# Filler instructions after semaphore waits on the Pool and Vector engines, and a new pair of waits before the x1 reload

A Trainium2 kernel in raw Bass, reviewed for correctness before it was run.

## The reference

~~~python
import numpy as np
import jax
import jax.numpy as jnp
def _softmax(x, axis=-1):
    return jax.nn.softmax(x, axis=axis)
def _gelu(x):
    return jax.nn.gelu(x, approximate=True)
def _silu(x):
    return jax.nn.silu(x)
def _sigmoid(x):
    return jax.nn.sigmoid(x)
def _layernorm(x, axis=-1, eps=1e-05):
    m = jnp.mean(x, axis=axis, keepdims=True)
    v = jnp.var(x, axis=axis, keepdims=True)
    return (x - m) / jnp.sqrt(v + eps)
def _scatter_add(tgt, idx, src, axis=0):
    return tgt.at[idx].add(src)
def _segment_sum(src, seg, n):
    return jax.ops.segment_sum(src, seg, n)
kernel_name = 'mk_xattn_ffn_d1_seqx_r4_e65c50'
def setup_inputs(seed: int=0):
    np.random.seed(seed)
    _w = jnp.asarray
    def _rec_inputs():
        import jax
        import jax.numpy as jnp
        _rk = jax.random.key(seed)
        x = -0.000125 + 0.9999 * jax.random.normal(jax.random.fold_in(_rk, 1), (4, 512, 512), jnp.float32)
        _lenS = 512 - jax.random.randint(jax.random.fold_in(_rk, 7), (4,), 0, max(1, 512 // 4) + 1, jnp.int32)
        _lenS2 = 512 - jax.random.randint(jax.random.fold_in(_rk, 8), (4,), 0, max(1, 512 // 4) + 1, jnp.int32)
        fside_BxS2xS2_0 = -3.05549e-07 + 0.0199987 * jax.random.normal(jax.random.fold_in(_rk, 11), (4, 512, 512), jnp.float32)
        _ctx_1024P = jax.random.normal(jax.random.fold_in(_rk, 12), (4, 16, 256), jnp.float32)
        _ctx_1024c = jax.random.dirichlet(jax.random.fold_in(_rk, 512), 0.3 * jnp.ones((16,), jnp.float32), (4, 512))
        _ctx_1024t = jnp.einsum('bsk,bkd->bsd', _ctx_1024c, _ctx_1024P)
        _ctx_1024t = _ctx_1024t * jax.lax.rsqrt(jnp.mean(jnp.square(_ctx_1024t)) + 1e-12) * 0.953939
        ctx_1024 = 6.82029e-06 + 0.0200006 * (_ctx_1024t + 0.3 * jax.random.normal(jax.random.fold_in(_rk, 612), (4, 512, 256), jnp.float32))
        return (x, fside_BxS2xS2_0, ctx_1024)
    x, fside_BxS2xS2_0, ctx_1024 = _rec_inputs()
    def _L0_xattn_setup():
        import jax, jax.numpy as jnp
        import numpy as np
        EPS = 1e-06
        QMAX = 127.0
        def _smooth_quant_linear(x, w):
            amax_x = jnp.max(jnp.abs(x), axis=0)
            amax_w = jnp.max(jnp.abs(w), axis=0)
            s = jnp.sqrt(jnp.maximum(amax_x, EPS) / jnp.maximum(amax_w, EPS))
            s = jnp.maximum(s, EPS)
            xs = x / s
            ws = w * s
            x_scale = jnp.maximum(jnp.max(jnp.abs(xs), axis=-1, keepdims=True), EPS) / QMAX
            w_scale = jnp.maximum(jnp.max(jnp.abs(ws), axis=-1, keepdims=True), EPS) / QMAX
            x_q = jnp.clip(jnp.round(xs / x_scale), -QMAX, QMAX)
            w_q = jnp.clip(jnp.round(ws / w_scale), -QMAX, QMAX)
            return x_q @ w_q.T * x_scale * w_scale.T
        def _expert_forward(xe, guw, dw):
            h = _smooth_quant_linear(xe, guw)
            gate, up = jnp.split(h, 2, axis=-1)
            a = jax.nn.silu(gate) * up
            return _smooth_quant_linear(a, dw)
        key = jax.random.key(seed)
        k1, k2, k3 = jax.random.split(key, 3)
        E, T, D, I = (8, 512, 512, 256)
        x = jax.random.normal(k1, (E, T, D), dtype=jnp.float32)
        gate_up_weight = jax.random.normal(k2, (E, 2 * I, D), dtype=jnp.float32) * 0.02
        down_weight = jax.random.normal(k3, (E, D, I), dtype=jnp.float32) * 0.02
        return {'x': x, 'gate_up_weight': gate_up_weight, 'down_weight': down_weight}
    _L0_xattn_all = _L0_xattn_setup()
    _L0_xattn_in = {k: v for k, v in _L0_xattn_all.items() if k in ()}
    del _L0_xattn_all
    def _L0_ffn_setup():
        import jax, jax.numpy as jnp
        import numpy as np
        NUM_EXPERTS = 8
        EXPERTS_PER_TOK = 2
        key = jax.random.key(seed)
        k1, k2, k3, k4, k5 = jax.random.split(key, 5)
        B, T, D, F, E = (4, 256, 512, 256, NUM_EXPERTS)
        return {'x': jax.random.normal(k1, (B, T, D), dtype=jnp.float32), 'router_w': jax.random.normal(k2, (D, E), dtype=jnp.float32) * 0.02, 'gate_proj': jax.random.normal(k3, (E, D, F), dtype=jnp.float32) * 0.02, 'up_proj': jax.random.normal(k4, (E, D, F), dtype=jnp.float32) * 0.02, 'down_proj': jax.random.normal(k5, (E, F, D), dtype=jnp.float32) * 0.02}
    _L0_ffn_all = _L0_ffn_setup()
    _L0_ffn_in = {k: v for k, v in _L0_ffn_all.items() if k in ('router_w', 'gate_proj', 'up_proj', 'down_proj')}
    del _L0_ffn_all
    return {'x': x, 'fside_BxS2xS2_0': fside_BxS2xS2_0, 'ctx_1024': ctx_1024, 'L0_ffn_router_w': _L0_ffn_in['router_w'], 'L0_ffn_gate_proj': _L0_ffn_in['gate_proj'], 'L0_ffn_up_proj': _L0_ffn_in['up_proj'], 'L0_ffn_down_proj': _L0_ffn_in['down_proj']}
def reference(x, fside_BxS2xS2_0, ctx_1024, L0_ffn_router_w, L0_ffn_gate_proj, L0_ffn_up_proj, L0_ffn_down_proj):
    import jax
    import jax.numpy as jnp
    def _L0_xattn_ref(x, gate_up_weight, down_weight):
        import jax, jax.numpy as jnp
        import numpy as np
        EPS = 1e-06
        QMAX = 127.0
        def _smooth_quant_linear(x, w):
            amax_x = jnp.max(jnp.abs(x), axis=0)
            amax_w = jnp.max(jnp.abs(w), axis=0)
            s = jnp.sqrt(jnp.maximum(amax_x, EPS) / jnp.maximum(amax_w, EPS))
            s = jnp.maximum(s, EPS)
            xs = x / s
            ws = w * s
            x_scale = jnp.maximum(jnp.max(jnp.abs(xs), axis=-1, keepdims=True), EPS) / QMAX
            w_scale = jnp.maximum(jnp.max(jnp.abs(ws), axis=-1, keepdims=True), EPS) / QMAX
            x_q = jnp.clip(jnp.round(xs / x_scale), -QMAX, QMAX)
            w_q = jnp.clip(jnp.round(ws / w_scale), -QMAX, QMAX)
            return x_q @ w_q.T * x_scale * w_scale.T
        def _expert_forward(xe, guw, dw):
            h = _smooth_quant_linear(xe, guw)
            gate, up = jnp.split(h, 2, axis=-1)
            a = jax.nn.silu(gate) * up
            return _smooth_quant_linear(a, dw)
        return jax.vmap(_expert_forward)(x, gate_up_weight, down_weight)
    def _L0_ffn_ref(x, router_w, gate_proj, up_proj, down_proj):
        import jax, jax.numpy as jnp
        import numpy as np
        NUM_EXPERTS = 8
        EXPERTS_PER_TOK = 2
        E, K = (NUM_EXPERTS, EXPERTS_PER_TOK)
        scores = jnp.einsum('btd,de->bte', x, router_w).astype(jnp.float32)
        routing_weights, routing_idx = jax.lax.top_k(jax.nn.softmax(scores, axis=-1), K)
        routing_weights = (routing_weights / jnp.sum(routing_weights, axis=-1, keepdims=True)).astype(x.dtype)
        onehot = jax.nn.one_hot(routing_idx, E, dtype=x.dtype)
        dispatch_mask = jnp.sum(onehot, axis=2)
        combine_weights = jnp.einsum('btke,btk->bte', onehot, routing_weights)
        dispatched = x[:, :, None, :] * dispatch_mask[..., None]
        gate = jnp.einsum('bted,edf->btef', dispatched, gate_proj)
        up = jnp.einsum('bted,edf->btef', dispatched, up_proj)
        act = jax.nn.silu(gate) * up
        expert_out = jnp.einsum('btef,efd->bted', act, down_proj)
        return jnp.einsum('bted,bte->btd', expert_out, combine_weights)
    x = x + _L0_xattn_ref(_layernorm(x, axis=-1), fside_BxS2xS2_0, ctx_1024)
    x = x + _L0_ffn_ref(_layernorm(x, axis=-1), L0_ffn_router_w, L0_ffn_gate_proj, L0_ffn_up_proj, L0_ffn_down_proj)
    return x
_drawn_inputs = setup_inputs
def setup_inputs(seed=0):
    import zlib
    import numpy as np
    out = dict(_drawn_inputs(seed))
    spreads = {}
    factors = {}
    for name, (base, spread) in spreads.items():
        noise = np.random.default_rng([zlib.crc32(name.encode()), seed]).standard_normal(out[name].shape)
        drawn = base * np.exp(spread * noise) if base else spread * noise
        out[name] = jnp.asarray(drawn.astype(out[name].dtype))
    for name, factor in factors.items():
        out[name] = (out[name] * factor).astype(out[name].dtype)
    return out
~~~

## The kernel before

This version passed the check below.

Parts that the change does not touch are left out, as marked.

~~~python
from contextlib import ExitStack
import concourse.bass as bass
from concourse import mybir
F32 = mybir.dt.float32
F16 = mybir.dt.float16
BF16 = mybir.dt.bfloat16
I32 = mybir.dt.int32
ALU = mybir.AluOpType
ACT = mybir.ActivationFunctionType
AX = mybir.AxisListType
P = 128
LN_EPS = 1e-5
EPS = 1e-6
QMAX = 127.0
ROUND = 12582912.0
X_SCALE = 256.0
A_SCALE = 16.0
C_SCALE = 1024.0
class Signals:
    def __init__(self, nc, ctx):
        self.nc, self.ctx, self.made = nc, ctx, {}
    def __call__(self, name):
        if name not in self.made:
            self.made[name] = self.ctx.enter_context(self.nc.semaphore(name))
        return self.made[name]
class Ring:
# ... lines 27 to 30 left out
    def before(self, half, k, u, b):
        first, second = self.uses
        if half == 0 and isinstance(b, int) and b == 0:
            n = sum(first[:k]) + u
            return n, n % 2
        if half == 1 and isinstance(b, int) and b == self.batches - 1:
            n = sum(first) + sum(second[:k]) + u
            one_pass, passes = sum(first) + sum(second), b
        else:
            n = sum(first) + sum(second[:k + 1 if half == 0 else k]) + sum(first[:k]) + u
            one_pass, passes = sum(first) + sum(second), (b - 1 if half == 0 else b)
        return passes * one_pass + n, n % 2
    def fill(self, pe, half, k, u, b):
        n, bank = self.before(half, k, u, b)
        if not (isinstance(n, int) and n < 2):
            pe.wait_ge(self.taken, n - 1)
        return self.psum[:, bank]
    def empty(self, eng, half, k, u, b):
        n, bank = self.before(half, k, u, b)
        eng.wait_ge(self.filled, n + 1)
        return self.psum[:, bank]
    def emptied(self, eng, half, k, u, b):
        eng.wait_ge(self.taken, self.before(half, k, u, b)[0] + 1)
def upto(b, per_batch, j=None):
    return b * per_batch + (per_batch if j is None else j + 1)
def is_first(b):
    return isinstance(b, int) and b == 0
def block_kernel(nc, x, w1, w2, router_w, gate_w, up_w, down_w, out):
    B, T, D = x.shape
    O1 = w1.shape[1]
    I = w2.shape[2]
    E, _, F = gate_w.shape
    J = T // P
    C = D // P
    IC = I // P
    FC = F // P
    NT = B * J
    N = B * T
    TOPK = 2
    TILES = (N * TOPK + E * (P - 1)) // P
    EPB = E // B
    PPB = 3 * EPB
    STEPS = 9
    assert TILES % 2 == 1 and O1 == T == D and 2 * I == O1 and C * F == FC * D
    halves_dram = nc.dram_tensor("token_halves", (N + P, 2 * D), F16).ap()
    with ExitStack() as ctx:
        def sb(name, shape, dt):
            return ctx.enter_context(nc.sbuf_tensor(name, shape, dt))
        def ps(name):
            return ctx.enter_context(nc.psum_tensor(name, [P, 2, 512], F32))
        sem = Signals(nc, ctx)
        gu_hi = sb("gu_hi", [P, E, C, 2 * F], F16)
        gu_lo = sb("gu_lo", [P, E, C, 2 * F], BF16)
        dn_hi = sb("dn_hi", [P, E, FC, D], F16)
        dn_lo = sb("dn_lo", [P, E, FC, D], BF16)
        identf = sb("identf", [P, P], F32)
        identh = sb("identh", [P, P], F16)
        identb = sb("identb", [P, P], BF16)
        below = sb("below", [P, P], BF16)
        onesb = sb("onesb", [P, P], BF16)
        power = sb("power", [P, 2, C], F32)
        rw = sb("rw", [P, C, E], F32)
        scores = sb("scores", [P, NT, E], F32)
        gather_at = sb("gather_at", [P, TILES], I32)
        slot_weight = sb("slot_weight", [P, TILES], F32)
        gu_at = sb("gu_at", [P, TILES], I32)
        dn_at = sb("dn_at", [P, TILES], I32)
        bank_t, bank_r, bank_q, bank_h = ps("bank_t"), ps("bank_r"), ps("bank_q"), ps("bank_h")
        def spread(ap, shape, axis):
            return ap.unsqueeze(axis).to_broadcast(shape)
        def at(t, b):
            return t[:, b] if isinstance(b, int) else t[:, bass.ds(b, 1)].squeeze(1)
        def row_of(t, b):
            return t[b] if isinstance(b, int) else t[bass.ds(b, 1)].squeeze(0)
        zeros = sb("zeros", [P, D], F32)
        part1 = ExitStack()
        def tmp(name, shape, dt):
            return part1.enter_context(nc.sbuf_tensor(name, shape, dt))
        x_in = tmp("x_in", [P, J, D], F32)
        w1_in = tmp("w1_in", [P, J, D], F32)
        w2_in = tmp("w2_in", [P, J, I], F32)
        xn = tmp("xn", [P, J, D], F32)
        rows1 = tmp("rows1", [P, 3, D], F32)
        h = tmp("h", [P, J, O1], F32)
        xa_q = tmp("xa_q", [P, J, D], BF16)
        wd_q = tmp("wd_q", [P, J, D], BF16)
        xqT = tmp("xqT", [P, C, T], BF16)
        wqT = tmp("wqT", [P, C, O1], BF16)
        av = tmp("av", [P, J, I], F32)
        rows2 = tmp("rows2", [P, 2, I], F32)
        row_w2 = tmp("row_w2", [P, D], F32)
        aqT = tmp("aqT", [P, IC, T], BF16)
        dqT = tmp("dqT", [P, IC, D], BF16)
        x1 = tmp("x1", [P, J, D], F32)
        xn2 = tmp("xn2", [P, J, D], F32)
        halves = tmp("halves", [P, J, 2, D], F16)
        xn2T = tmp("xn2T", [P, 2, D], F32)
        stage = tmp("stage", [P, 2, C * F], F32)
        stats = tmp("stats", [P, 2, J, 6], F32)
        mv = tmp("mv", [P, 2, J, 2], F32)
        rstd = tmp("rstd", [P, 2, J], F32)
        shift = tmp("shift", [P, 2, J], F32)
        amax = [tmp(f"amax{k}", [P, 2, n], F32) for k, n in ((0, C), (1, IC))]
        ratio = [tmp(f"ratio{k}", [P, n], F32) for k, n in ((0, C), (1, IC))]
        smooth = [tmp(f"smooth{k}", [P, 2, n], F32) for k, n in ((0, C), (1, IC))]
        rmax = tmp("rmax", [P, 2, 2, J], F32)
        scale = tmp("scale", [P, 2, 2, J], F32)
        inv = tmp("inv", [P, 2, 2, J], F32)
        a_q, d_q = xa_q[:, :, 0:I], wd_q[:, :, 0:I]
        x_dram = x.rearrange("b (p j) d -> b p j d", j=J)
        out_dram = out[0:N].rearrange("(b p j) d -> b p j d", b=B, j=J)
        halves_out = halves_dram[0:N].rearrange("(b p j) d -> b p (j d)", b=B, j=J)
        w1_dram = w1.rearrange("b (j p) d -> b p j d", p=P)
        w2_dram = w2.rearrange("b (j p) i -> b p j i", p=P)
        expert_dram = (gate_w.rearrange("e (c p) f -> e p c f", p=P), up_w.rearrange("e (c p) f -> e p c f", p=P),
                       down_w.rearrange("e (c p) d -> e p c d", p=P))
        def staged(m):
            return stage[:, m % 2].rearrange("p (c f) -> p c f", c=C if m % 3 < 2 else FC)
        def parts(b, m):
            e = b * EPB + m // 3
            if m % 3 < 2:
                cols = slice(m % 3 * F, (m % 3 + 1) * F)
                return at(gu_hi, e)[:, :, cols], at(gu_lo, e)[:, :, cols]
            return at(dn_hi, e), at(dn_lo, e)
        ring_t = Ring(bank_t, sem("t_filled"), sem("t_taken"), B, STEPS, {0: C, 2: C}, {0: 2 * IC})
        ring_r = Ring(bank_r, sem("r_filled"), sem("r_taken"), B, STEPS, {3: 2, 7: 1}, {2: 2, 6: 1})
        ring_q = Ring(bank_q, sem("q_filled"), sem("q_taken"), B, STEPS, {6: 2, 7: 2}, {5: 1, 6: 1, 8: J + 2})
        ring_h = Ring(bank_h, sem("h_filled"), sem("h_taken"), B, STEPS, {7: J}, {6: J})
        def woven(eng, first, second):
            def run(part, k, b):
                if k in part:
                    part[k](b)
            def both(b):
                for k in range(STEPS):
                    run(second, k, b)
                    run(first, k, b + 1)
            for k in range(STEPS):
                run(first, k, 0)
            both(0)
            with eng.Fori(1, B - 1) as b:
                both(b)
            for k in range(STEPS):
                run(second, k, B - 1)
        block = part1.enter_context(nc.Block())
        @block.sync
        def _(sp):
            sp.dma_start(rw[:], router_w.rearrange("(c p) e -> p c e", p=P)).then_inc(sem("router_in"), 16)
            def load_first(b):
                if not is_first(b):
                    sp.wait_ge(sem("xn_ready"), upto(b, J) - J)
                sp.dma_start(x_in[:], row_of(x_dram, b)).then_inc(sem("x_in"), 16)
                if not is_first(b):
                    sp.wait_ge(sem("wq_ready"), upto(b, 1) - 1)
                sp.dma_start(w1_in[:], row_of(w1_dram, b)).then_inc(sem("w1_in"), 16)
            def load_second(b):
                if not is_first(b):
                    sp.wait_ge(sem("dq_ready"), upto(b, 1) - 1)
                sp.dma_start(w2_in[:], row_of(w2_dram, b)).then_inc(sem("w2_in"), 16)
                if not is_first(b):
                    values = [v if isinstance(b, int) else sp.snap(v) for v in (upto(b, J) - J, 16 * (upto(b, 1) - 1))]
                    sp.wait_ge(sem("xn2_ready"), values[0])
                    sp.wait_ge(sem("x1_stored"), values[1])
                sp.dma_start(x1[:], row_of(x_dram, b)).then_inc(sem("x_again"), 16)
            def load_experts(b, ms):
                for m in ms:
                    if not (is_first(b) and m < 2):
                        sp.wait_ge(sem("lo_done"), upto(b, PPB, m) - 2)
                    sp.dma_start(staged(m), row_of(expert_dram[m % 3], b * EPB + m // 3)).then_inc(sem(f"stage_in{m % 2}"), 16)
            def store(b):
                sp.wait_ge(sem("x1_ready"), upto(b, J))
                sp.dma_start(row_of(out_dram, b), x1[:]).then_inc(sem("x1_stored"), 16)
                sp.wait_ge(sem("hi_half"), upto(b, 1))
                sp.wait_ge(sem("lo_half"), upto(b, 1))
                sp.dma_start(row_of(halves_out, b), halves[:].rearrange("p j k d -> p (j k d)")).then_inc(sem("halves_stored"), 16)
            woven(sp, {0: load_first}, {0: lambda b: (load_second(b), load_experts(b, range(0, 2))),
                                        2: lambda b: load_experts(b, range(2, 3)),
                                        4: lambda b: load_experts(b, range(3, 4)),
                                        6: lambda b: load_experts(b, range(4, 5)),
                                        7: lambda b: load_experts(b, range(5, 6)), 8: store})
            sp.wait_ge(sem("zeroed"), 1)
            sp.dma_start(out[N:N + P], zeros[:]).then_inc(sem("pad_stored"), 16)
            sp.dma_start(halves_dram[N:N + P], zeros[:].bitcast(F16)).then_inc(sem("pad_stored"), 16)
            sp.wait_ge(sem("pad_stored"), 32)
            sp.wait_ge(sem("router_in"), 16)
            sp.wait_ge(sem("x1_stored"), 16 * B)
            sp.wait_ge(sem("halves_stored"), 16 * B)
        @block.gpsimd
        def _(pool):
            pool.memset(identf[:], 0.0).then_inc(sem("blank"), 1)
            pool.memset(below[:], 1.0).then_inc(sem("blank"), 1)
            pool.memset(power[:, 0], -0.5).then_inc(sem("constants"), 1)
            pool.memset(power[:, 1], 0.5).then_inc(sem("constants"), 1)
            pool.wait_ge(sem("blank"), 2)
            pool.affine_select(out=identf[:], in_=identf[:], compare_op=ALU.not_equal, fill=1.0, base=0,
                               pattern=[[-1, P]], channel_multiplier=1).then_inc(sem("constants"), 1)
            pool.affine_select(out=below[:], in_=below[:], compare_op=ALU.is_gt, fill=0.0, base=0,
                               pattern=[[1, P]], channel_multiplier=-1).then_inc(sem("constants"), 1)
            pool.wait_ge(sem("constants"), 4)
            pool.tensor_copy(identb[:], identf[:]).then_inc(sem("idents"), 1)
            pool.tensor_copy(identh[:], identf[:]).then_inc(sem("idents"), 1)
            pool.memset(onesb[:], 1.0).then_inc(sem("constants"), 1)
            pool.memset(zeros[:], 0.0).then_inc(sem("zeroed"), 1)
            def split(b, ms):
                for m in ms:
                    hi, lo = parts(b, m)
                    pool.wait_ge(sem("hi_done"), upto(b, PPB, m))
                    pool.tensor_tensor(lo, staged(m), hi, ALU.subtract).then_inc(sem("lo_done"), 1)
            def root(out_ap, in_ap, which, ready, done, b):
                pool.wait_ge(ready, upto(b, 1))
                pool.tensor_tensor(out_ap, in_ap, power[:, which, 0:in_ap.shape[1]], ALU.pow).then_inc(done, 1)
            def first1(b):
                root(rstd[:, 0], mv[:, 0, :, 1], 0, sem("var0"), sem("rstd0"), b)
            def first3(b):
                root(smooth[0][:, 1], ratio[0][:], 1, sem("ratio0"), sem("root0"), b)
            def first4(b):
                ring_r.emptied(pool, 0, 3, 1, b)
                pool.tensor_tensor(w1_in[:], w1_in[:], spread(rows1[:, 1], [P, J, D], 1), ALU.mult).then_inc(sem("ws_ready"), 1)
            def first6(b):
                pool.wait_ge(sem("wq_up"), upto(b, 1))
                if not is_first(b):
                    pool.wait_ge(ring_q.filled, ring_q.before(1, 6, 0, b - 1)[0] + 1)
                pool.tensor_scalar(wd_q[:], w1_in[:], ROUND, None, ALU.subtract).then_inc(sem("wq_ready"), 1)
            def second2(b):
                root(smooth[1][:, 1], ratio[1][:], 1, sem("ratio1"), sem("root1"), b)
            def second3(b):
                ring_r.emptied(pool, 1, 2, 1, b)
                pool.tensor_tensor(w2_in[:], w2_in[:], spread(rows2[:, 1], [P, J, I], 1), ALU.mult).then_inc(sem("ds_ready"), 1)
            def second5(b):
                pool.wait_ge(sem("dq_up"), upto(b, 1))
                pool.tensor_scalar(d_q, w2_in[:], ROUND, None, ALU.subtract).then_inc(sem("dq_ready"), 1)
            def second7(b):
                pool.wait_ge(sem("x_again"), 16 * upto(b, 1))
                for j in range(J):
                    ring_h.emptied(pool, 1, 6, j, b)
                    pool.tensor_tensor(x1[:, j], x1[:, j], xn2[:, j], ALU.add).then_inc(sem("x1_ready"), 1)
            def second8(b):
                root(rstd[:, 1], mv[:, 1, :, 1], 0, sem("var1"), sem("rstd1"), b)
                split(b, range(5, 6))
                pool.wait_ge(sem("xn2_ready"), upto(b, J))
                pool.wait_ge(sem("hi_half"), upto(b, 1))
                if not is_first(b):
                    pool.wait_ge(sem("halves_stored"), 16 * (upto(b, 1) - 1))
                pool.tensor_tensor(halves[:, :, 1], xn2[:], halves[:, :, 0], ALU.subtract).then_inc(sem("lo_half"), 1)
            woven(pool, {1: first1, 3: first3, 4: first4, 6: first6},
                  {0: lambda b: split(b, range(0, 1)), 1: lambda b: split(b, range(1, 2)), 2: second2,
                   3: second3, 4: lambda b: split(b, range(2, 3)), 5: second5, 6: lambda b: split(b, range(3, 5)),
                   7: second7, 8: second8})
        @block.vector
        def _(dve):
            def layernorm_stats(b, which, src):
                for j in range(J):
                    dve.bn_stats(stats[:, which, j], src[:, j]).then_inc(sem(f"stats{which}"), 1)
                dve.wait_ge(sem("idents"), 2)
                dve.wait_ge(sem(f"stats{which}"), upto(b, J))
                for j in range(J):
                    dve.bn_aggr(mv[:, which, j], stats[:, which, j]).then_inc(sem(f"moments{which}"), 1)
                dve.wait_ge(sem(f"moments{which}"), upto(b, J))
                dve.tensor_scalar(mv[:, which, :, 1], mv[:, which, :, 1], LN_EPS, None, ALU.add).then_inc(sem(f"var{which}"), 1)
            def layernorm_shift(b, which):
                dve.scalar_tensor_tensor(out=shift[:, which], in0=mv[:, which, :, 0], scalar=-1.0, in1=rstd[:, which],
                                         op0=ALU.mult, op1=ALU.mult).then_inc(sem(f"shift{which}"), 1)
            def column_max(b, half, k, use, dst, chunks):
                for c in range(chunks):
                    bank = ring_t.empty(dve, half, k, use + c, b)
                    dve.tensor_reduce(dst[:, c:c + 1], bank, AX.X, ALU.max,
                                      apply_absolute_value=True).then_inc(ring_t.taken, 1)
            def smoothing(b, half, last):
                done = sem(f"clamped{half}")
                ring_t.emptied(dve, half, *last, b)
                dve.tensor_scalar(amax[half][:], amax[half][:], EPS, None, ALU.max).then_inc(done, 1)
                dve.wait_ge(done, upto(b, 2, 0))
                dve.reciprocal(ratio[half][:], amax[half][:, 1]).then_inc(done, 1)
                dve.wait_ge(done, upto(b, 2, 1))
                dve.tensor_tensor(ratio[half][:], ratio[half][:], amax[half][:, 0], ALU.mult).then_inc(sem(f"ratio{half}"), 1)
            def smoothing_end(b, half):
                done = sem(f"smooth{half}")
                dve.wait_ge(sem(f"root{half}"), upto(b, 1))
                dve.tensor_scalar(smooth[half][:, 1], smooth[half][:, 1], EPS, None, ALU.max).then_inc(done, 1)
                dve.wait_ge(done, upto(b, 2, 0))
                dve.reciprocal(smooth[half][:, 0], smooth[half][:, 1]).then_inc(done, 1)
            def row_scales(b, half, side, src, ready):
                done = sem(f"row_max{half}{side}")
                dve.wait_ge(ready, upto(b, 1))
                dve.tensor_reduce(rmax[:, half, side], src, AX.X, ALU.max, apply_absolute_value=True).then_inc(done, 1)
                dve.wait_ge(done, upto(b, 2, 0))
                dve.tensor_scalar(scale[:, half, side], rmax[:, half, side], EPS, 1.0 / QMAX, ALU.max,
                                  ALU.mult).then_inc(done, 1)
                dve.wait_ge(done, upto(b, 2, 1))
                dve.reciprocal(inv[:, half, side], scale[:, half, side]).then_inc(sem(f"inv{half}{side}"), 1)
            def first0(b):
                dve.wait_ge(sem("x_in"), 16 * upto(b, 1))
                layernorm_stats(b, 0, x_in)
            def first1(b):
                dve.wait_ge(sem("rstd0"), upto(b, 1))
                layernorm_shift(b, 0)
                column_max(b, 0, 0, 0, amax[0][:, 1], C)
            def first2(b):
                column_max(b, 0, 2, 0, amax[0][:, 0], C)
                smoothing(b, 0, (2, C - 1))
            def first3(b):
                smoothing_end(b, 0)
            def first4(b):
                ring_r.emptied(dve, 0, 3, 0, b)
                dve.tensor_tensor(xn[:], xn[:], spread(rows1[:, 0], [P, J, D], 1), ALU.mult).then_inc(sem("xs_ready"), 1)
                row_scales(b, 0, 0, xn[:], sem("xs_ready"))
            def first5(b):
                row_scales(b, 0, 1, w1_in[:], sem("ws_ready"))
# ... lines 338 to 389 left out
        def _(act):
# ... lines 391 to 461 left out
            def second8(b):
                highs(b, range(5, 6))
                normalise(b, 1, x1, xn2, sem("xn2_ready"))
                act.wait_ge(sem("xn2_ready"), upto(b, J))
                if not is_first(b):
                    act.wait_ge(sem("halves_stored"), 16 * (upto(b, 1) - 1))
                act.activation(halves[:, :, 0], xn2[:], ACT.Copy).then_inc(sem("hi_half"), 1)
                for half in range(J // 2):
# ... lines 470 to 473 left out
                    tile = b * J + 2 * half
                    dst = scores[:, tile:tile + 2] if isinstance(b, int) else scores[:, bass.ds(tile, 2)]
                    act.activation(dst, bank[:, 0:2 * E].rearrange("p (j e) -> p j e", e=E), ACT.Copy,
                                   scale=1.0 / X_SCALE).then_inc(ring_q.taken, 1)
# ... lines 478 to 480 left out
        def _(pe):
            pe.wait_ge(sem("idents"), 2)
            pe.wait_ge(sem("router_in"), 16)
            def transpose_columns(half, k, use, b, src, chunks):
                for c in range(chunks):
                    bank = ring_t.fill(pe, half, k, use + c, b)
                    for j in range(J):
                        ins = pe.transpose(bank[:, j * P:(j + 1) * P], src[:, j, c * P:(c + 1) * P], identf[:])
                    ins.then_inc(ring_t.filled, 1)
            def transpose_quantised(half, k, use, b, src, chunks):
# ... lines 491 to 497 left out
            def as_row(half, k, u, b, columns):
                bank = ring_r.fill(pe, half, k, u, b)
                n = columns.shape[1]
                for c in range(n):
                    ins = pe.matmul(bank[:, c * P:(c + 1) * P], columns[:, c:c + 1].to_broadcast([P, P]), identf[:],
                                    start=True, stop=True)
                ins.then_inc(ring_r.filled, 1)
# ... lines 505 to 549 left out
            def second8(b):
                for half in range(J // 2):
                    pe.wait_ge(sem("xn2_ready"), upto(b, J, 2 * half + 1))
                    for j in range(2):
                        bank = ring_q.fill(pe, 1, 8, 3 * half + j, b)
                        for c in range(C):
                            ins = pe.transpose(bank[:, c * P:(c + 1) * P], xn2[:, 2 * half + j, c * P:(c + 1) * P], identf[:])
                        ins.then_inc(ring_q.filled, 1)
                    ring_q.emptied(pe, 1, 8, 3 * half + 1, b)
# ... lines 559 to 567 left out
        K = TOPK
        def buf(name, shape, dt=F32):
            return ctx.enter_context(nc.sbuf_tensor(name, shape, dt))
# ... lines 571 to 587 left out
        tile_of = buf("tile_of", [P, K, NT])
        lane_of = buf("lane_of", [P, K, NT])
        weight = buf("weight", [P, K, NT])
        weight_hi = buf("weight_hi", [P, K, NT], F16)
        weight_lo = buf("weight_lo", [P, K, NT])
        in_lane = buf("in_lane", [P, K * NT, P], F16)
        in_tile = buf("in_tile", [P, K * NT, TILES])
        packed = buf("packed", [P, K * NT, 3, TILES], F16)
        expert_of = buf("expert_of", [P, TILES])
        ended = buf("ended", [P, TILES, E])
        unused = buf("unused", [P, TILES])
        table = buf("table", [P, 3 * TILES])
        gather_idx = [buf(f"gather_idx{k}", [P, 1], I32) for k in range(2)]
        scatter_idx = [buf(f"scatter_idx{k}", [P, 1], I32) for k in range(2)]
        xg = [buf(f"xg{k}", [P, 2 * D], F16) for k in range(2)]
        xT = [buf(f"xT{k}", [P, 2, C, P], F16) for k in range(2)]
        gated = [buf(f"gated{k}", [P, F]) for k in range(2)]
        act_hl = [buf(f"act_hl{k}", [P, 2, F], F16) for k in range(2)]
        aT = [buf(f"aT{k}", [P, 2, FC, P], F16) for k in range(2)]
        y = [buf(f"y{k}", [P, D]) for k in range(2)]
        bank_x, bank_gu, bank_a, bank_y = bank_t, bank_r, bank_q, bank_h
        gu_hi_at, gu_lo_at = (t[:].rearrange("p e c f -> p (e c f)") for t in (gu_hi, gu_lo))
        dn_hi_at, dn_lo_at = (t[:].rearrange("p e c d -> p (e c d)") for t in (dn_hi, dn_lo))
        acc_rows = out
        LAST = TILES - 1
        class Tile:
            def __init__(self, m, k):
                self.parity, self.half, self.i = k % 2, m + k // 2, 2 * m + k
                self.number = self.i if isinstance(self.i, int) else None
            def column(self, t):
                return t[:, self.i:self.i + 1] if self.number is not None else t[:, bass.ds(self.i, 1)]
        def over_tiles(eng, step):
            for k in range(3):
                step(0, k)
            with eng.Fori(1, (TILES - 3) // 2) as m:
                step(m, 1)
                step(m, 2)
            step(0, TILES - 2)
            step(0, TILES - 1)
        block = ctx.enter_context(nc.Block())
        @block.gpsimd
        def _(pool):
            pool.iota(lane[:], [[1, P]], base=0, channel_multiplier=0, allow_small_or_imprecise_dtypes=True).then_inc(sem("numbers"), 1)
            pool.iota(preference[:], [[-1, E]], base=E, channel_multiplier=0, allow_small_or_imprecise_dtypes=True).then_inc(sem("numbers"), 1)
            pool.iota(token[:].rearrange("p (b j) -> p b j", b=B), [[T, B], [1, J]], base=1, channel_multiplier=J,
                      allow_small_or_imprecise_dtypes=True).then_inc(sem("numbers"), 1)
            pool.iota(pad_row[:], [[0, 1]], base=N + 1, channel_multiplier=1, allow_small_or_imprecise_dtypes=True).then_inc(sem("numbers"), 1)
            def gather(m, k):
                t = Tile(m, k)
                if not (t.number is not None and t.number < 2):
                    pool.wait_ge(sem("x_filled"), t.i - 1)
                pool.tensor_copy(gather_idx[t.parity][:], t.column(gather_at)).then_inc(sem("gather_idx"), 1)
                pool.wait_ge(sem("numbers"), 4)
                pool.wait_ge(sem("gather_idx"), t.i + 1)
                pool.indirect_dma_start(out=xg[t.parity][:], out_offset=None, in_=halves_dram,
                                        in_offset=bass.IndirectOffsetOnAxis(ap=gather_idx[t.parity][:, 0:1], axis=0)
                                        ).then_inc(sem(f"gathered{t.parity}"), 16)
            def scatter(m, k):
                t = Tile(m, k)
                pool.tensor_copy(scatter_idx[t.parity][:], t.column(gather_at)).then_inc(sem("scatter_idx"), 1)
                pool.wait_ge(sem("scatter_idx"), t.i + 1)
                pool.wait_ge(sem("y_taken"), t.i + 1)
                if t.number != 0:
                    pool.wait_ge(sem("added"), 16 * t.i)
                pool.indirect_dma_start(out=acc_rows, out_offset=bass.IndirectOffsetOnAxis(ap=scatter_idx[t.parity][:, 0:1], axis=0),
                                        in_=y[t.parity][:], in_offset=None, compute_op=ALU.add).then_inc(sem("added"), 16)
            pool.wait_ge(sem("gather_ready"), 1)
            for k in range(3):
                gather(0, k)
            def step(m, k):
                t = Tile(m, k)
                if t.number is None or t.number + 3 < TILES:
                    gather(m, k + 3)
                if t.number != 0:
                    scatter(m, k - 1)
            for k in range(3):
                step(0, k)
            with pool.Fori(1, (TILES - 5) // 2) as m:
                step(m, 1)
                step(m, 2)
            for k in range(TILES - 4, TILES):
                step(0, k)
            scatter(0, LAST)
            pool.wait_ge(sem("added"), 16 * TILES)
        @block.vector
        def _(dve):
            steps = [0]
            def then(ins):
                steps[0] += 1
                ins.then_inc(sem("route"), 1)
                dve.wait_ge(sem("route"), steps[0])
            shape = [P, NT, E]
            dve.wait_ge(sem("numbers"), 4)
            then(dve.tensor_reduce(total[:], scores[:], AX.X, ALU.max))
            dve.tensor_tensor(work[:], scores[:], spread(total[:], shape, 2), ALU.subtract).then_inc(sem("shifted"), 1)
            dve.wait_ge(sem("exp_done"), 1)
            then(dve.tensor_reduce(total[:], prob[:], AX.X, ALU.add))
            then(dve.reciprocal(total[:], total[:]))
            then(dve.tensor_tensor(prob[:], prob[:], spread(total[:], shape, 2), ALU.mult))
            for k in range(K):
                then(dve.tensor_reduce(best[:, k], prob[:], AX.X, ALU.max))
                then(dve.tensor_tensor(work[:], prob[:], spread(best[:, k], shape, 2), ALU.is_equal))
                then(dve.tensor_tensor(work[:], work[:], spread(preference[:], shape, 1), ALU.mult))
                then(dve.tensor_reduce(pick[:, k], work[:], AX.X, ALU.max))
                then(dve.tensor_tensor(chosen[:, k], spread(preference[:], shape, 1), spread(pick[:, k], shape, 2), ALU.is_equal))
                if k == 0:
                    then(dve.scalar_tensor_tensor(out=prob[:], in0=chosen[:, 0], scalar=-2.0, in1=prob[:], op0=ALU.mult, op1=ALU.add))
            dve.tensor_tensor(mask[:], chosen[:, 0], chosen[:, 1], ALU.add).then_inc(sem("mask_ready"), 1)
            then(dve.tensor_tensor(total[:], best[:, 0], best[:, 1], ALU.add))
            then(dve.reciprocal(total[:], total[:]))
            then(dve.tensor_scalar(total[:], total[:], C_SCALE, None, ALU.mult))
            then(dve.tensor_tensor(weight[:], best[:], spread(total[:], [P, K, NT], 1), ALU.mult))
            then(dve.tensor_copy(weight_hi[:], weight[:]))
            then(dve.tensor_tensor(weight_lo[:], weight[:], weight_hi[:], ALU.subtract))
            dve.wait_ge(sem("ranked"), 1)
            then(dve.tensor_copy(run_a[:].rearrange("p t e -> p (t e)"), bank_r[:, 1, 0:NT * E]))
            then(dve.tensor_copy(slot[:].rearrange("p t e -> p (t e)"), bank_r[:, 0, 0:NT * E]))
# ... lines 705 to 707 left out
            while step < NT:
                dve.tensor_copy(b2[:, 0:step], a[:, 0:step])
                then(dve.tensor_tensor(b2[:, step:], a[:, step:], a[:, :NT - step], ALU.add))
                a, b2, step = b2, a, 2 * step
            then(dve.tensor_scalar(count[:], a[:, NT - 1], 1.0 / P, 0.5 - 0.5 / P, ALU.mult, ALU.add))
            then(dve.tensor_scalar(count[:], count[:], ROUND, ROUND, ALU.add, ALU.subtract))
            then(dve.tensor_copy(ends[0][:], count[:]))
            c, d, step = ends[0], ends[1], 1
            while step < E:
                dve.tensor_copy(d[:, 0:step], c[:, 0:step])
                then(dve.tensor_tensor(d[:, step:], c[:, step:], c[:, :E - step], ALU.add))
                c, d, step = d, c, 2 * step
            then(dve.tensor_tensor(count[:], c[:], count[:], ALU.subtract))
            then(dve.tensor_scalar(count[:], count[:], float(P), None, ALU.mult))
            then(dve.tensor_tensor(slot[:], slot[:], a[:], ALU.add))
            then(dve.tensor_tensor(slot[:], slot[:], spread(count[:], shape, 1), ALU.add))
            for k in range(K):
                then(dve.tensor_tensor(work[:], chosen[:, k], slot[:], ALU.mult))
                then(dve.tensor_reduce(pos[:, k], work[:], AX.X, ALU.add))
            then(dve.tensor_scalar(tile_of[:], pos[:], 1.0 / P, 0.5 / P - 0.5, ALU.mult, ALU.add))
            then(dve.tensor_scalar(tile_of[:], tile_of[:], ROUND, ROUND, ALU.add, ALU.subtract))
            then(dve.scalar_tensor_tensor(out=lane_of[:], in0=tile_of[:], scalar=-float(P), in1=pos[:], op0=ALU.mult, op1=ALU.add))
            flat = lambda t: t[:].rearrange("p k t -> p (k t)")
            dve.tensor_tensor(in_lane[:], spread(lane[:], [P, K * NT, P], 1), spread(flat(lane_of), [P, K * NT, P], 2), ALU.is_equal)
# ... lines 732 to 739 left out
            then(dve.tensor_tensor(ended[:], spread(c[:], [P, TILES, E], 1), spread(lane[:, 0:TILES], [P, TILES, E], 2), ALU.is_le))
            then(dve.tensor_reduce(expert_of[:], ended[:], AX.X, ALU.add))
            then(dve.tensor_scalar(expert_of[:], expert_of[:], float(E - 1), None, ALU.min))
            dve.tensor_scalar(gu_at[:], expert_of[:], float(C * 2 * F), None, ALU.mult).then_inc(sem("experts_known"), 1)
# ... lines 744 to 746 left out
            then(dve.tensor_scalar(unused[:], table[:, 0:TILES], 0.0, pad_row[:, 0:1], ALU.is_equal, ALU.mult))
            dve.scalar_tensor_tensor(out=gather_at[:], in0=table[:, 0:TILES], scalar=-1.0, in1=unused[:], op0=ALU.add,
                                     op1=ALU.add).then_inc(sem("gather_ready"), 1)
            then(dve.tensor_tensor(slot_weight[:], table[:, TILES:2 * TILES], table[:, 2 * TILES:], ALU.add))
            dve.tensor_scalar(slot_weight[:], slot_weight[:], 1.0 / (C_SCALE * A_SCALE), None, ALU.mult).then_inc(sem("weights_ready"), 1)
            def take_x(m, k):
# ... lines 753 to 884 left out
_INS = ["x", "fside_BxS2xS2_0", "ctx_1024", "L0_ffn_router_w", "L0_ffn_gate_proj", "L0_ffn_up_proj", "L0_ffn_down_proj"]
def kernel(**inputs):
# ... lines 887 to 891 left out
    for name in _INS:
        a = np.ascontiguousarray(inputs[name])
        arrays[f"in_{name}"] = a
        args.append(nc.dram_tensor(f"in_{name}", a.shape, mybir.dt.from_np(a.dtype), kind="ExternalInput").ap())
    B, T, D = arrays["in_x"].shape
    args.append(nc.dram_tensor("out", (B * T + P, D), F32, kind="ExternalOutput").ap())
# ... lines 898 to 901 left out
~~~

## The change

The change places a tiny dummy instruction between a semaphore wait and the instruction it guards, on the Pool queue (`hold`) and in the Vector engine's layer-norm statistics. These dummies take over from extra waits that were already satisfied and acted only as spacing. The reload of `x1` now waits for the two stores of the previous batch, `x1_stored` and `halves_stored`, using one shared value instead of two snapped registers. The arithmetic of the kernel is meant to stay the same.

~~~diff
--- before.py
+++ after.py
@@ -95,8 +95,12 @@
         slot_weight = sb("slot_weight", [P, TILES], F32)
         gu_at = sb("gu_at", [P, TILES], I32)
         dn_at = sb("dn_at", [P, TILES], I32)
         bank_t, bank_r, bank_q, bank_h = ps("bank_t"), ps("bank_r"), ps("bank_q"), ps("bank_h")
+        hold_p = sb("hold_p", [P, 1], F32)
+        hold_v = sb("hold_v", [P, 1], F32)
+        def hold(pool):
+            pool.tensor_tensor(hold_p[:], identf[:, 0:1], identf[:, 0:1], ALU.add)
         def spread(ap, shape, axis):
             return ap.unsqueeze(axis).to_broadcast(shape)
         def at(t, b):
             return t[:, b] if isinstance(b, int) else t[:, bass.ds(b, 1)].squeeze(1)
@@ -186,11 +190,11 @@
                 if not is_first(b):
                     sp.wait_ge(sem("dq_ready"), upto(b, 1) - 1)
                 sp.dma_start(w2_in[:], row_of(w2_dram, b)).then_inc(sem("w2_in"), 16)
                 if not is_first(b):
-                    values = [v if isinstance(b, int) else sp.snap(v) for v in (upto(b, J) - J, 16 * (upto(b, 1) - 1))]
-                    sp.wait_ge(sem("xn2_ready"), values[0])
-                    sp.wait_ge(sem("x1_stored"), values[1])
+                    stored = 16 * (upto(b, 1) - 1)
+                    sp.wait_ge(sem("x1_stored"), stored)
+                    sp.wait_ge(sem("halves_stored"), stored)
                 sp.dma_start(x1[:], row_of(x_dram, b)).then_inc(sem("x_again"), 16)
             def load_experts(b, ms):
                 for m in ms:
                     if not (is_first(b) and m < 2):
@@ -248,16 +252,18 @@
             def first6(b):
                 pool.wait_ge(sem("wq_up"), upto(b, 1))
                 if not is_first(b):
                     pool.wait_ge(ring_q.filled, ring_q.before(1, 6, 0, b - 1)[0] + 1)
+                hold(pool)
                 pool.tensor_scalar(wd_q[:], w1_in[:], ROUND, None, ALU.subtract).then_inc(sem("wq_ready"), 1)
             def second2(b):
                 root(smooth[1][:, 1], ratio[1][:], 1, sem("ratio1"), sem("root1"), b)
             def second3(b):
                 ring_r.emptied(pool, 1, 2, 1, b)
                 pool.tensor_tensor(w2_in[:], w2_in[:], spread(rows2[:, 1], [P, J, I], 1), ALU.mult).then_inc(sem("ds_ready"), 1)
             def second5(b):
                 pool.wait_ge(sem("dq_up"), upto(b, 1))
+                hold(pool)
                 pool.tensor_scalar(d_q, w2_in[:], ROUND, None, ALU.subtract).then_inc(sem("dq_ready"), 1)
             def second7(b):
                 pool.wait_ge(sem("x_again"), 16 * upto(b, 1))
                 for j in range(J):
@@ -279,10 +285,10 @@
         def _(dve):
             def layernorm_stats(b, which, src):
                 for j in range(J):
                     dve.bn_stats(stats[:, which, j], src[:, j]).then_inc(sem(f"stats{which}"), 1)
-                dve.wait_ge(sem("idents"), 2)
                 dve.wait_ge(sem(f"stats{which}"), upto(b, J))
+                dve.tensor_copy(hold_v[:], identf[:, 0:1])
                 for j in range(J):
                     dve.bn_aggr(mv[:, which, j], stats[:, which, j]).then_inc(sem(f"moments{which}"), 1)
                 dve.wait_ge(sem(f"moments{which}"), upto(b, J))
                 dve.tensor_scalar(mv[:, which, :, 1], mv[:, which, :, 1], LN_EPS, None, ALU.add).then_inc(sem(f"var{which}"), 1)
@@ -636,10 +642,10 @@
                 t = Tile(m, k)
                 if not (t.number is not None and t.number < 2):
                     pool.wait_ge(sem("x_filled"), t.i - 1)
                 pool.tensor_copy(gather_idx[t.parity][:], t.column(gather_at)).then_inc(sem("gather_idx"), 1)
-                pool.wait_ge(sem("numbers"), 4)
                 pool.wait_ge(sem("gather_idx"), t.i + 1)
+                hold(pool)
                 pool.indirect_dma_start(out=xg[t.parity][:], out_offset=None, in_=halves_dram,
                                         in_offset=bass.IndirectOffsetOnAxis(ap=gather_idx[t.parity][:, 0:1], axis=0)
                                         ).then_inc(sem(f"gathered{t.parity}"), 16)
             def scatter(m, k):
@@ -648,8 +654,9 @@
                 pool.wait_ge(sem("scatter_idx"), t.i + 1)
                 pool.wait_ge(sem("y_taken"), t.i + 1)
                 if t.number != 0:
                     pool.wait_ge(sem("added"), 16 * t.i)
+                hold(pool)
                 pool.indirect_dma_start(out=acc_rows, out_offset=bass.IndirectOffsetOnAxis(ap=scatter_idx[t.parity][:, 0:1], axis=0),
                                         in_=y[t.parity][:], in_offset=None, compute_op=ALU.add).then_inc(sem("added"), 16)
             pool.wait_ge(sem("gather_ready"), 1)
             for k in range(3):
~~~

## The check

The check is the build for the chip, then a run in the instruction-level simulator with its race detector on. The run must end, and the outputs must be finite and agree with the reference within bounds. The ways it can end:

A. it passes
B. a data race: two accesses to the same memory (SBUF, PSUM or DRAM) that nothing orders, a PSUM bank conflict among them
C. a semaphore race: a wait that different increments can meet, or an increment or clear that is not ordered with a wait and can change what the wait sees
D. deadlock or hang: instructions wait on each other for ever, whether the build finds the cycle, the simulator stops, or the run times out
E. NaN or inf turns up in an output or on the way
F. wrong values: finite, but they differ from the reference by more than the check allows
G. a read of memory that was never written or still holds another tile's data, or an access out of bounds
H. the build refuses the kernel: no space, an operand or instruction that the hardware rules do not allow, or a check of the builder such as low-precision accumulation
I. the chip stops the program with an error

## The review, before the run

**Reload of `x1` (sync queue).** The wait on `xn2_ready` is gone.
- Besides Pool's in-place add, which raises the `x1_ready` that the store waits for, the readers of the old `x1` are the store DMA, the Vector `bn_stats` and ScalarE's `normalise`.
- The store is covered by `sp.wait_ge(sem("x1_stored"), stored)` with `stored = 16*b`.
- `normalise` is covered transitively. ScalarE waits for `xn2_ready` before it increments `hi_half`, `store` waits for `hi_half` and `lo_half` before the halves DMA, and the reload waits for `halves_stored >= 16*b`.
- `bn_stats` precedes `var1`, `rstd1` and `normalise`.
- Only one store per semaphore is in flight at each wait, so 16*b has one meaning.
- `store(b-1)` comes before `load_second(b)` on the same queue, so there is no cycle.
- Unsnapped expressions of `b` are already used in other waits.

**`hold_p` (Pool).** Only Pool writes it and nothing reads it, so write-after-write is the only concern.
- The holds in `first6(b)` and `second5(b)` are separated by the `ds_ready` to `dq_up` chain.
- `second5(b)` and `first6(b+1)` are separated by `dq_ready`, PE's transposes of `d_q`, and Pool's wait on `ring_q.filled`.
- In the second block each hold follows Pool's wait on its own `gather_idx` or `scatter_idx` increment, which was issued after the previous hold.

`hold` reads `identf` only after `pool.wait_ge(sem("constants"), 4)`, so that read is ordered.

**Removed `numbers` wait.** `gather` uses none of the four iotas directly. `gather_ready` comes from the Vector engine, which waits for `numbers` itself. The index copy is still waited on before the indirect DMA, and so is the previous `added` in `scatter`.

**`hold_v` and `identf` (Vector).** This place deserves the least trust.
- The old code had `dve.wait_ge(sem("idents"), 2)` in `layernorm_stats`. The change deletes it and adds `dve.tensor_copy(hold_v[:], identf[:, 0:1])`.
- `identf` is written by Pool in the same block, first by `pool.memset(identf[:], 0.0)` and then by `affine_select`. Those writes are published through `blank`, `constants` and `idents`.
- On the first trip the Vector engine passes only two waits before the copy. One is `x_in >= 16`, raised by a sync DMA that never waited on Pool. The other is `stats0 >= 4`, raised by the Vector engine itself.
- Neither wait carries Pool's progress. The first wait in the shown Vector code that does is `rstd0`, and it comes later, in `first1`.
- The copy reads column 0, and both Pool instructions write that column.

In time the read should land late. The 1 MiB `x_in` load and four `bn_stats` take microseconds, while Pool's two small writes come first in its queue. The value read is therefore probably initialised, and `hold_v` is never used, so neither NaN nor a wrong output is expected. That is luck of timing, not an order. A detector that follows semaphore edges would report the Pool write against the Vector read. Only a wait in the omitted Vector lines, before the call to `woven`, could close this, and the old wait's place inside the helper argues against one.

Later `hold_v` writes are ordered by the wait on `moments`.

**Space.** At 32-byte padding, the persistent tensors plus part one come to about 212,500 bytes per partition. The SBUF page of the Trainium skill gives about 208 KiB usable, which is 212,992 bytes. The two new columns add at most 64 bytes at that padding, so it is tight but fits.

**Operands.** The `[P, 1]` fp32 add on GpSimd and the copy on the Vector engine are legal SBUF operations. Both buffers come from `ctx`, so they outlive part one.

Chances: A 15, B 74, C 2, D 2, E 1, F 1, G 2, H 3, I 0.

Forecast: B

## The result

The version failed with a data race.

~~~text
RaceCondition: Single-core race (core 0)
READ(identf) without proper synchronization with prior op WRITE(identf) which is Pool instruction #10, but this READ is only synchronized with Pool instructions through #4.
Prior Instruction I-195 :  PL TensorScalarAffineSelect out=[dt.float32@identf_set:[[128, 128], [1, 128]]] in=[R[Pool_val_1065353216_196], dt.float32@identf_set:[[128, 128], [1, 128]]] base=0 pattern=[[-1, 128]] channel_multiplier=1 compare_op=AluOpType.not_equal fill_value=nan  update:S[constants]++1
Current Instruction I-443 : DVE TensorCopy wait:S[stats0]>=4 out=[dt.float32@hold_v_set:[[1, 128], [1, 1]]] in=[dt.float32@identf_set:[[128, 128], [1, 1]]] 
~~~

## The repair

A later version passed the same check. Against the failing version:

~~~diff
--- before.py
+++ after.py
@@ -281,19 +281,19 @@
                   {0: lambda b: split(b, range(0, 1)), 1: lambda b: split(b, range(1, 2)), 2: second2,
                    3: second3, 4: lambda b: split(b, range(2, 3)), 5: second5, 6: lambda b: split(b, range(3, 5)),
                    7: second7, 8: second8})
         @block.vector
         def _(dve):
             def layernorm_stats(b, which, src):
                 for j in range(J):
                     dve.bn_stats(stats[:, which, j], src[:, j]).then_inc(sem(f"stats{which}"), 1)
                 dve.wait_ge(sem(f"stats{which}"), upto(b, J))
-                dve.tensor_copy(hold_v[:], identf[:, 0:1])
+                dve.tensor_copy(hold_v[:], stats[:, which, 0, 0:1])
                 for j in range(J):
                     dve.bn_aggr(mv[:, which, j], stats[:, which, j]).then_inc(sem(f"moments{which}"), 1)
                 dve.wait_ge(sem(f"moments{which}"), upto(b, J))
                 dve.tensor_scalar(mv[:, which, :, 1], mv[:, which, :, 1], LN_EPS, None, ALU.add).then_inc(sem(f"var{which}"), 1)
             def layernorm_shift(b, which):
                 dve.scalar_tensor_tensor(out=shift[:, which], in0=mv[:, which, :, 0], scalar=-1.0, in1=rstd[:, which],
                                          op0=ALU.mult, op1=ALU.mult).then_inc(sem(f"shift{which}"), 1)
             def column_max(b, half, k, use, dst, chunks):
                 for c in range(chunks):
~~~

## Why

The fault is one new line in the Vector engine's `layernorm_stats`, `dve.tensor_copy(hold_v[:], identf[:, 0:1])`, together with the deletion of `dve.wait_ge(sem("idents"), 2)` from the same helper. The first makes the Vector engine read `identf`. The second removes the only wait in that helper that followed Pool's writes to it.

Pool writes `identf` twice in the same block: `pool.memset(identf[:], 0.0)`, and then the in-place `affine_select` that sets the diagonal and increments `constants`. Pool then passes `pool.wait_ge(sem("constants"), 4)`. Four increments come before that wait, two from `power` and two from the `affine_select` pair, so it covers the `identf` write. Only after it does Pool issue the two copies that raise `idents`. A wait for `idents >= 2` therefore implies that `identf` is finished.

The message pins the trip. The reader waits on `S[stats0]>=4`, with `J = T // P = 512 // 128 = 4` and `upto(0, 4) = 4`, so this is the first call, `first0(0)`, with `which` 0. In code order the Vector engine has by then passed `dve.wait_ge(sem("x_in"), 16 * upto(b, 1))`. It issues four `bn_stats` and waits on `stats0`, which those same four raise. In the printed code the first `x_in` load waits for nothing from Pool, and `stats0` is the Vector engine's own count. Neither tells it that the `affine_select` has finished.

The detector says the same. The prior write is Pool instruction #10, the `TensorScalarAffineSelect`, and the read is synchronised with Pool only through #4.

Later trips are ordered. `first1(0)` waits for `rstd0`, which Pool raises in `root` after its `constants` wait. Only the first call was exposed.

The repair changes the source of the copy to `stats[:, which, 0, 0:1]`. That column is written by the Vector engine's own `bn_stats` for `j` 0. The line directly above, `dve.wait_ge(sem(f"stats{which}"), upto(b, J))`, waits for all four `bn_stats` of the trip, so the read is ordered by a semaphore. The copy stays in the same place between the wait and `bn_aggr`.

This cures the race rather than hiding it, because the copy no longer reads data that Pool writes. Restoring the `idents` wait ahead of the copy would also order the read (not run).

The repair is that one line. The reload of `x1` with its two store waits, the `hold(pool)` calls and the removal of the `numbers` wait in `gather` all stand unchanged in the version that passed. They had no part in the failure.

The evidence does not settle which instruction Pool #4 is, since registers and waits may be counted in the numbering. The message reports missing order, not a stale value.

## On a chip

Probably no harm: `hold_v` is new in this change and is only ever a destination, so a stale `identf` value would reach no output, and in practice only the checker objects. This rests on the code; the architecture page of the Trainium skill does call unsynchronised concurrent access to the same memory a real hazard, and a copy whose result was used would be exposed to it.

## The review in hindsight

The review forecast B and named the line and the engines that the tool then reported. The deciding step was to list every wait the Vector engine passes before the copy on the first trip and ask who raises each one: "Neither wait carries Pool's progress." It also found that the first Vector wait to carry Pool's progress, `rstd0`, comes only in `first1`, which explains why the first call is the exposed one.

It kept the timing argument apart from the ordering argument. It granted that the read probably lands late, and still held that a detector following semaphore edges would object. The one opening it left was a wait in the omitted Vector lines. The message's "only synchronized with Pool instructions through #4" closes that. Its judgement that the `x1` reload, the Pool holds and the dropped `numbers` wait were ordered is borne out by the repaired version, which keeps all three and passes. No real flaw shows.

## What to carry to other kernels

A dummy instruction used as spacing is still an access: check the order of its operands as for any other read. When a wait that looks redundant is deleted, check whether any later line, kept or added in the same change, needs the order it gave, above all on the first trip, before any later wait has carried the other engine's progress. A filler can instead read data that the wait just above it already covers, as the repaired copy does with the engine's own `stats`; the order of its destination still has to be checked. A result that nobody uses does not exempt the read from the race detector.
